# A change to a kernel

A Trainium2 kernel in raw Bass. Each change is traced through the code before it is run; then its result is given, and at the end why.

## The inputs

From the reference program:

~~~python
kernel_name = 'mk_sandwich_d4_jaxref_r8_2a1848'
~~~

The reference program's inputs, by name, type and shape:

~~~text
L0_attn_x: float32 [16, 256, 128]
L0_attn_v_first: float32 [8, 64, 128]
L0_attn_ln_pre_w: float32 [128]
L0_attn_ln_pre_b: float32 [128]
L0_attn_ln_attn_w: float32 [128]
L0_attn_ln_attn_b: float32 [128]
L0_attn_ln_ffn_w: float32 [128]
L0_attn_ln_ffn_b: float32 [128]
L0_attn_x_r: float32 [128]
L0_attn_x_w: float32 [128]
L0_attn_x_k: float32 [128]
L0_attn_x_v: float32 [128]
L0_attn_x_a: float32 [128]
L0_attn_x_g: float32 [128]
L0_attn_w0: float32 [128]
L0_attn_w1: float32 [128, 64]
L0_attn_w2: float32 [64, 128]
L0_attn_a0: float32 [128]
L0_attn_a1: float32 [128, 64]
L0_attn_a2: float32 [64, 128]
L0_attn_g1: float32 [128, 128]
L0_attn_g2: float32 [128, 128]
L0_attn_k_k: float32 [128]
L0_attn_k_a: float32 [128]
L0_attn_r_k: float32 [16, 8]
L0_attn_W_r: float32 [128, 128]
L0_attn_W_k: float32 [128, 128]
L0_attn_W_v: float32 [128, 128]
L0_attn_W_o: float32 [128, 128]
L0_attn_gn_w: float32 [128]
L0_attn_gn_b: float32 [128]
L0_attn_ffn_x_k: float32 [128]
L0_attn_W_ffn1: float32 [128, 512]
L0_attn_W_ffn2: float32 [512, 128]
L0_ffn_shared_w1: float32 [512, 128]
L0_ffn_shared_b1: float32 [512]
L0_ffn_shared_w2: float32 [128, 512]
L0_ffn_shared_b2: float32 [128]
L0_ffn_router_w: float32 [8, 128]
L0_ffn_router_b: float32 [8]
L0_ffn_spec_w1: float32 [8, 512, 128]
L0_ffn_spec_b1: float32 [8, 512]
L0_ffn_spec_w2: float32 [8, 128, 512]
L0_ffn_spec_b2: float32 [8, 128]
L1_attn_Wqkvg: float32 [512, 128]
L1_attn_bqkvg: float32 [512]
L1_attn_wave_frequency: float32 [16]
L1_attn_wave_damping: float32 [16]
L1_attn_wave_phase: float32 [16]
L1_attn_field_coupling: float32 [16, 16]
L1_attn_Wout: float32 [128, 128]
L1_attn_bout: float32 [128]
L1_ffn_wqkv: float32 [2, 128, 1536]
L1_ffn_q_scale: float32 [2, 64]
L1_ffn_k_scale: float32 [2, 64]
L1_ffn_wo: float32 [2, 512, 128]
L1_ffn_ln_g: float32 [2, 128]
L1_ffn_ln_b: float32 [2, 128]
L1_ffn_w1: float32 [2, 128, 682]
L1_ffn_b1: float32 [2, 682]
L1_ffn_w2: float32 [2, 341, 128]
L1_ffn_b2: float32 [2, 128]
L2_attn_W_in: float32 [128, 2320]
L2_attn_conv_w: float32 [256, 4]
L2_attn_conv_b: float32 [256]
L2_attn_delta_param: float32 [16]
L2_attn_W_gate: float32 [128, 256]
L2_attn_norm_w: float32 [256]
L2_attn_W_out: float32 [256, 128]
L2_ffn_gate_w: float32 [8, 128]
L2_ffn_w1: float32 [512, 8, 128]
L2_ffn_b1: float32 [8, 512]
L2_ffn_w2: float32 [128, 8, 512]
L2_ffn_b2: float32 [8, 128]
L3_attn_norm_scale: float32 [128]
L3_attn_w_in: float32 [128, 644]
L3_attn_conv_weight: float32 [4, 256]
L3_attn_conv_bias: float32 [256]
L3_attn_A_log: float32 [4]
L3_attn_dt_bias: float32 [4]
L3_attn_w_out: float32 [256, 128]
L3_ffn_ln1_weight: float32 [128]
L3_ffn_ln1_bias: float32 [128]
L3_ffn_ln2_weight: float32 [128]
L3_ffn_ln2_bias: float32 [128]
L3_ffn_qkv_weight: float32 [192, 128]
L3_ffn_proj_weight: float32 [128, 128]
L3_ffn_router_weight: float32 [128, 8]
L3_ffn_moe_w1: float32 [8, 128, 256]
L3_ffn_moe_w2: float32 [8, 256, 128]
~~~

## The kernel

This version passes the check below. Parts that the changes do not touch are left out, as marked.

~~~python
from contextlib import ExitStack
import numpy as np
import concourse.bass as bass
from concourse import mybir
F32 = mybir.dt.float32
BF16 = mybir.dt.bfloat16
ALU = mybir.AluOpType
ACT = mybir.ActivationFunctionType
AX = mybir.AxisListType
SEQS, SEQ, C = 16, 256, 128
P = 128
TILES = SEQS * SEQ // P
PAIRS = SEQS // 2
PT = 4
PN = PT * P
EPS = 1e-5
BIG = 1e30
class Core:
    def __init__(self, nc, ctx, dram):
        self.nc, self.ctx, self.dram = nc, ctx, dram
# ... lines 21 to 32 left out
        self.bank = [ctx.enter_context(nc.psum_tensor(f"bank{i}", [P, 512], F32)) for i in range(8)]
    def norm_buffers(self, name, rows, ctx=None):
        return [self.sb(f"{name}_parts", [P, rows, 6], ctx=ctx), self.sb(f"{name}_moments", [P, rows, 2], ctx=ctx),
                self.sb(f"{name}_rstd", [P, rows], ctx=ctx), self.sb(f"{name}_shifted", [P, rows], ctx=ctx)]
    def sb(self, name, shape, dtype=F32, ctx=None):
        return (ctx or self.ctx).enter_context(self.nc.sbuf_tensor(name, shape, dtype))
    def sem(self, name):
        handle = self.nc.alloc_semaphore(name)
        self.semaphores.append(handle)
        return handle
# ... lines 43 to 48 left out
        self.core, self.rows, self.eps = core, rows, eps
        self.parts, self.moments, self.rstd, self.shifted = buffers
# ... lines 51 to 73 left out
    def __init__(self, core, name, keep_rows, turned, last=False, bank=7):
        self.core, self.keep_rows, self.turned, self.last = core, keep_rows, turned, last
# ... lines 76 to 94 left out
        last = dve.tensor_tensor(x, x, core.branch[:], ALU.add)
# ... lines 96 to 132 left out
    nc, dram = core.nc, core.dram
# ... lines 134 to 228 left out
def moe_block(core, name, tail, shared, bias, normalised, chunks, capacity=None, source_t=None, base=None):
    nc, dram = core.nc, core.dram
    heads = EXPERTS + (1 if shared else 0)
# ... lines 232 to 234 left out
    with ExitStack() as ctx:
# ... lines 236 to 249 left out
        if capacity:
            earlier = core.sb(f"{name}_earlier", [P, P], ctx=ctx)
            ones = core.sb(f"{name}_ones", [P, P], ctx=ctx)
# ... lines 253 to 257 left out
        weights_in = core.sem(f"{name}_weights_in")
# ... lines 259 to 269 left out
        loads = 3 + (2 if bias else 0) + (1 if shared else 0) + (2 if capacity else 0)
# ... lines 271 to 282 left out
        def _(sp):
# ... lines 284 to 291 left out
            if capacity:
                sp.dma_start(earlier[:], dram["earlier"]).then_inc(weights_in, 16)
                sp.dma_start(ones[:], dram["ones"]).then_inc(weights_in, 16)
        @block.tensor
        def _(pe):
            pe.wait_ge(weights_in, 16 * loads)
# ... lines 298 to 361 left out
        def _(act):
            act.wait_ge(weights_in, 16 * loads)
            with act.Fori(0, PAIRS // 2) as m:
                for k in range(2):
                    act.wait_ge(logit_rows_up, m * 2 + k + 1)
                    act.wait_ge(logits_up, m * 2)
                    act.activation(logit_rows[:, k, :], rbank[k][0:EXPERTS, :], ACT.Identity,
                                   bias=router_b[:, 0:1] if shared else 0.0).then_inc(logit_rows_down, 1)
            act.wait_ge(exp_asked, 1)
            act.activation(weights[:], weights[:], ACT.Exp).then_inc(exp_done, 1)
            def pair(i, has_tail):
                for e in range(heads):
                    if (turn := slot_turn(i, e)) is not None:
                        act.wait_ge(out_up, turn)
                    for f in range(chunks):
                        n = e * chunks + f
                        act.wait_ge(hidden_up, i * per_pair + n + 1)
                        act.activation(hid[:, e % 2, f, :], hbank[n % 4][:], ACT.Gelu_apprx_tanh,
                                       bias=b1[:, n:n + 1] if bias else 0.0).then_inc(hidden_done, 1)
# ... lines 381 to 396 left out
        def _(dve):
# ... lines 398 to 405 left out
            if capacity:
                dve.sem_inc(picks_ready, 1)
                dve.wait_ge(weights_in, 16 * loads)
# ... lines 409 to 460 left out
class TurnedNorm:
    def __init__(self, core, name, ctx, bank, eps=None):
        self.core, self.bank = core, bank
        self.norm = Norm(core, name, PT, core.eps if eps is None else eps, core.norm_buffers(name, PT, ctx))
        self.rows = core.sb(f"{name}_rows", [P, PT, C], ctx=ctx)
        self.rows_ready, self.turned = core.sem(f"{name}_rows_ready"), core.sem(f"{name}_turned")
# ... lines 467 to 470 left out
    def dve_rows(self, dve, i, row_of):
        dve.wait_ge(self.turned, i)
# ... lines 473 to 475 left out
    def pe(self, pe, i):
# ... lines 477 to 480 left out
        last.then_inc(self.turned, 1)
    def act(self, act, i, out, scale, shift):
        act.wait_ge(self.turned, i + 1)
        return act.activation(out, self.bank[:], ACT.Identity, bias=shift, scale=scale).then_inc(self.taken, 1)
def attention_over_sequences(core):
    nc, dram = core.nc, core.dram
    HEADS, GROUPS, HD = 16, 4, 8
    PER = HEADS // GROUPS
    GW = (PER + 2) * HD
    LAGS = SEQS
    SCALE = float(1.0 / np.sqrt(HD).astype(np.float32))
    with ExitStack() as ctx:
        qkv = core.sb("attn_qkv", [P, TILES, GROUPS * GW], ctx=ctx)
        scores = core.sb("attn_scores", [P, TILES * HEADS, LAGS], ctx=ctx)
# ... lines 495 to 503 left out
        weights_in = core.sem("attn_weights_in")
# ... lines 505 to 558 left out
        with ExitStack() as inner:
# ... lines 560 to 598 left out
            def _(act):
                act.wait_ge(exp_asked, 1)
                act.activation(scores[:], scores[:], ACT.Exp).then_inc(exp_done, 1)
# ... lines 602 to 648 left out
        with ExitStack() as inner:
# ... lines 650 to 656 left out
            def _(dve):
                share_rows = share[:].rearrange("p (t h) -> p t h", h=HEADS)
                def scale(i):
# ... lines 660 to 721 left out
class Rms(Norm):
# ... lines 723 to 731 left out
    def scale(self, dve, turn, out_of, row_of):
# ... lines 733 to 736 left out
def ssm_block(core, name, tail, heads, mamba):
    nc, dram = core.nc, core.dram
    INNER, STATE, TAPS = 2 * C, 64, 4
# ... lines 740 to 742 left out
    bc_items = 2 if mamba else 2 * heads * STATE // P
    units = 2 * heads
    SPAN = 3 * P
    items = ([("turn_in", 0)] if mamba else []) + [("x", c) for c in range(CH)] + [("dt", 0)]
    bc_order = list(range(bc_items)) if mamba else [*range(bc_items // 2, bc_items), *range(bc_items // 2)]
    items += [("bc", b) for b in bc_order] + [("gate", g) for g in range(2)]
# ... lines 749 to 755 left out
    tail_at = (0, 2, 4, 6) if mamba else (1, 4, 7, 10)
    with ExitStack() as ctx:
        sb = lambda n, shape, dtype=F32: core.sb(f"{name}_{n}", shape, dtype, ctx=ctx)
        sem = lambda n: core.sem(f"{name}_{n}")
        wx, wdt = sb("wx", [P, INNER]), sb("wdt", [P, heads])
        wbc, wgate = sb("wbc", [P, bc_items, P if not mamba else STATE]), sb("wgate", [P, INNER])
# ... lines 762 to 768 stand in the diff
            x_rows = sb("x_rows", [P, PT, INNER])
# ... lines 770 to 776 stand in the diff
        gate = sb("gate", [P, PT, INNER])
        raw, bent, delta, logs, cum = (sb(n, [heads, PN]) for n in ("raw", "bent", "delta", "logs", "cum"))
        ones_dt = sb("ones_dt", [heads, SEQ])
        part16, parts = sb("part16", [heads, PN], BF16), sb("parts", [96, PN], BF16)
        decay, mixer = sb("decay", [P, 2, SPAN]), sb("mixer", [P, 2, SPAN])
# ... lines 782 to 785 left out
        if mamba:
            dt_rows, scores = sb("dt_rows", [P, PT, heads]), sb("scores", [P, SPAN])
# ... lines 788 to 796 left out
            rms = Rms(core, f"{name}_rms", PT, rms_eps, core.norm_buffers(f"{name}_rms", PT, ctx))
        weights_in, ready = sem("weights_in"), sem("ready")
        up = sem("work_up")
        down = [sem("work_down_even"), sem("work_down_odd")]
        padded_ready, conv_ready, x_bent = sem("padded_ready"), sem("conv_ready"), sem("x_bent")
# ... lines 802 to 813 stand in the diff
                w, i = late_items.index((kind, n)), i + 1
                if not (isinstance(i, int) and i == PAIRS):
                    w += LATE_AT
            elif isinstance(i, int) and i == 0:
                w = first_items.index((kind, n))
# ... lines 819 to 821 left out
            return i * W - len(late_items) + w, w % 2, i * (W // 2) - 1 + w // 2
        def wait_up(eng, i, kind, n):
            eng.wait_ge(up, place(i, kind, n)[0] + 1)
        @block.sync
        def _(sp):
# ... lines 827 to 834 stand in the diff
            pool.memset(ones_dt[:], 1.0)
            pool.memset(parts[:], 0.0)
            pool.memset(padded[:], 0.0)
            if not mamba:
# ... lines 839 to 860 left out
        def _(pe):
            pe.wait_ge(weights_in, 16 * loads)
            pe.wait_ge(folded, 1)
            source = in_rows[:]
            def run_item(i, kind, n):
                _, side, before = place(i, kind, n)
                if not (isinstance(before, int) and before < 1):
# ... lines 868 to 879 left out
                elif kind == "bc":
                    rows = STATE if mamba else P
# ... lines 882 to 919 left out
                last.then_inc(up, 1)
            def late_of(i):
                for kind, n in late_items:
                    run_item(i, kind, n)
# ... lines 924 to 961 stand in the diff
                    if h == 0 and not (isinstance(i, int) and j == 0):
                        pe.wait_ge(y_taken, i * 2 + j)
                    m = mixer[:, u % 2, :]
                    if not mamba:
                        c, k = divmod(h, EACH)
                        x = [x_wide[:, 2 * j + t, c, k * P:(k + 1) * P] for t in range(2)]
                        pe.matmul(ybank[:, c * SEQ:(c + 1) * SEQ], x[0], m[:, 0:SEQ], start=(k == 0), stop=False)
                        pe.matmul(ybank[:, c * SEQ + P:(c + 1) * SEQ], x[1], m[:, SEQ:SPAN], start=False,
                                  stop=(k == EACH - 1)).then_inc(y_up, 1)
                        return
                    at = [slice(t * INNER + h * HD, t * INNER + (h + 1) * HD) for t in range(2)]
# ... lines 973 to 975 left out
                    pe.matmul(ybank[:, at[1]], m[:, SEQ:SPAN], x[1], start=False, stop=True).then_inc(y_up, 1)
                if not mamba:
                    pe.wait_ge(staged, i + 1)
                for w, (kind, n) in enumerate(first_items[:-1]):
                    if w == LATE_AT and has_late:
                        late_of(i - 1)
                    item(kind, n)
                pe.wait_ge(parts_ready, i + 1)
# ... lines 984 to 993 stand in the diff
                    if u == tail_at[3] and has_late and tail.turned:
                        tail.pe(pe, i - 1)
            pair(0, False)
            with pe.Fori(1, PAIRS) as i:
                pair(i, True)
            late_of(PAIRS - 1)
            if tail.turned:
                tail.pe(pe, PAIRS - 1)
        @block.scalar
        def _(act):
            act.wait_ge(weights_in, 16 * loads)
# ... lines 1005 to 1007 left out
            if mamba:
                act.activation(head_cols[:, 1:2], head_cols[:, 1:2], ACT.Exp).then_inc(soft_ready, 1)
            def pair(i, has_late):
                def take(kind, n):
                    if has_late and (kind, n) == first_items[LATE_AT]:
# ... lines 1013 to 1016 left out
                if mamba:
                    bank, sign = take("turn_in", 0)
                    act.activation(in_t[:], bank[:], ACT.Identity, scale=cols[:, 0:1]).then_inc(sign, 1)
                for c in range(CH):
                    bank, sign = take("x", c)
                    act.wait_ge(conv_ready, i * CH)
                    ins = act.activation(padded[:, c, :, TAPS - 1:], bank[:].rearrange("p (j t) -> p j t", j=2),
                                         ACT.Identity)
                    ins.then_inc(sign, 1)
                act.drain()
                act.sem_inc(padded_ready, 1)
                bank, sign = take("dt", 0)
                act.wait_ge(parts_ready, i)
                act.activation(raw[:], bank[0:heads, :], ACT.Identity).then_inc(sign, 1)
                act.drain()
                act.activation(bent[:], raw[:], ACT.Abs, bias=head_cols[:, 0:1])
# ... lines 1033 to 1035 left out
                act.activation(bent[:], bent[:], ACT.Exp, scale=-1.0)
                act.drain()
                act.activation(bent[:], bent[:], ACT.Ln, bias=1.0)
                act.drain()
                act.sem_inc(raw_ready, 1)
                for b in bc_order:
                    if not mamba and b < bc_items // 2 and b % 2:
                        continue
                    bank, sign = take("bc", b)
                    rows = STATE if mamba else P
                    if b == bc_order[0]:
                        act.wait_ge(scores_up, i * (2 if mamba else units))
                    if mamba:
                        act.activation(bc[0:rows, b, :], bank[0:rows, :], ACT.Identity).then_inc(sign, 1)
# ... lines 1050 to 1060 stand in the diff
                    act.activation(gate[:].rearrange("p t c -> p (t c)")[:, g * PN:(g + 1) * PN], bank[:],
                                   ACT.Silu if mamba else ACT.Sigmoid).then_inc(sign, 1)
                for c in range(CH):
# ... lines 1064 to 1080 stand in the diff
            def late_of(i):
                turned_y(i, 1)
                if not mamba:
                    act.drain()
                    act.sem_inc(summed, 1)
# ... lines 1086 to 1102 left out
            pair(0, False)
            with act.Fori(1, PAIRS) as i:
                pair(i, True)
            late_of(PAIRS - 1)
            if tail.turned:
# ... lines 1108 to 1115 stand in the diff
                dve.wait_ge(soft_ready, 1)
                dve.tensor_scalar(head_cols[:, 1:2], head_cols[:, 1:2], -1.0, None, ALU.mult)
            else:
                for c in range(CH):
                    dve.tensor_scalar(wout[:, c, :], wout[:, c, :], cols[:, c:c + 1], None, ALU.mult)
            dve.drain()
            dve.sem_inc(folded, 1)
            def used(i):
                if not (isinstance(i, int) and i == 0):
                    wait_up(dve, i - 1, "turn_x", CH - 1)
            def take_gated(i, j):
                dve.wait_ge(y_up, i * units + (j + 1) * heads)
# ... lines 1128 to 1131 left out
                else:
                    at = slice(j * SEQ, (j + 1) * SEQ)
# ... lines 1134 to 1138 left out
            def take_out(i):
# ... lines 1140 to 1142 left out
                else:
                    rms.scale(dve, i, lambda r: core.branch[:, r, :], lambda r: core.branch[:, r, :])
                dve.drain()
            def pair(i, has_late):
                if mamba:
                    rms.find_moments(dve, lambda r: core.normed[:, i * PT + r, :])
                    used(i)
                    rms.scale(dve, i, lambda r: scaled[:, r, :],
# ... lines 1151 to 1154 left out
                if has_late:
                    take_gated(i - 1, 1)
                dve.wait_ge(padded_ready, i + 1)
                for k in range(TAPS):
                    for c in range(CH):
                        tap = taps[:, c, k:k + 1]
                        shifted = padded[:, c, :, k:k + SEQ]
                        if k == 0:
                            ins = dve.tensor_scalar(conv[:, c], shifted, tap, taps[:, c, TAPS:TAPS + 1],
                                                    ALU.mult, ALU.add)
                        else:
                            ins = dve.scalar_tensor_tensor(conv[:, c], shifted, tap, conv[:, c], ALU.mult, ALU.add)
                        if k == TAPS - 1:
                            ins.then_inc(conv_ready, 1)
                    dve.drain()
                dve.wait_ge(raw_ready, i + 1)
                dve.wait_ge(y_up, i * units)
# ... lines 1172 to 1180 left out
                for j in range(2):
                    at = slice(j * SEQ, (j + 1) * SEQ)
                    dve.tensor_tensor_scan(cum[:, at], ones_dt[:], logs[:, at], 0.0, ALU.mult, ALU.add)
                dve.drain()
                for part in range(3):
                    dve.tensor_copy(part16[:], cum[:])
                    dve.drain()
                    dve.tensor_copy(parts[32 * part:32 * part + heads, :], part16[:])
                    if part < 2:
# ... lines 1190 to 1198 left out
                if not mamba:
                    dve.wait_ge(scores_up, i * units)
                    for b in range(1, bc_items // 2, 2):
                        _, w, _ = place(i, "bc", b)
                        wait_up(dve, i, "bc", b)
                        dve.tensor_copy(b_rows[:, b, :], work[w][:]).then_inc(down[w], 1)
                for c in range(CH):
# ... lines 1206 to 1210 left out
                    if mamba:
                        for t in range(PT):
                            each = heads // CH
                            ins = dve.tensor_tensor(out[:, t].rearrange("p (h d) -> p h d", d=HD),
                                                    bank[:, t].rearrange("p (h d) -> p h d", d=HD),
                                                    dt_rows[:, t, c * each:(c + 1) * each].unsqueeze(2).broadcast_to(
                                                        [P, each, HD]), ALU.mult)
                    else:
                        out = x_wide[:, :, c].rearrange("p t (h k) -> p t h k", k=P + HD)[:, :, :, 0:HD]
                        ins = dve.tensor_copy(out, bank.rearrange("p t (h d) -> p t h d", d=HD))
                    ins.then_inc(down[w], 1)
                for u in range(units):
                    j, h = divmod(u, heads)
                    n = i * units + u
                    if not mamba:
                        dve.wait_ge(scores_up, n + 1)
# ... lines 1227 to 1244 stand in the diff
                        if u == tail_at[0]:
                            take_out(i - 1)
                            tail.dve_branch(dve, i - 1)
                        elif u == tail_at[1]:
                            tail.dve_stream(dve, i - 1)
                        elif u == tail_at[2]:
# ... lines 1251 to 1257 left out
def local_layer(core, layer, tail):
    nc, dram = core.nc, core.dram
    name = f"local{layer}"
    HEADS, HD = 8, 64
    INNER = HEADS * HD
    CH = INNER // P
    HID = int(C * 4 * 2 / 3)
    FC = -(-HID // P)
    HALF = C // 2
    WINDOWS = SEQ // 64
# ... lines 1268 to 1273 left out
    def live(s):
        return not isinstance(s, int) or 0 <= s < SEQS
    def frame_items(s):
        return [[item for item in slot if live(s + ahead_of[item])] for slot in frame_slots]
    def frame_base(s):
        if isinstance(s, int):
# ... lines 1280 to 1288 left out
    def occurs(kind, step):
        return not isinstance(step, int) or 0 <= step - pairs_back[kind] < PAIRS
    def items_at(items, step):
        return [kind for kind in items if occurs(kind, step)]
    def taken_before(items, step):
        if isinstance(step, int):
# ... lines 1295 to 1303 left out
    with ExitStack() as ctx:
        sb = lambda n, shape, dtype=F32: core.sb(f"{name}_{n}", shape, dtype, ctx=ctx)
        sem = lambda n: core.sem(f"{name}_{n}")
# ... lines 1307 to 1310 left out
        ident16, masks = sb("ident16", [P, P], BF16), sb("masks", [P, WINDOWS * P], BF16)
# ... lines 1312 to 1327 left out
        weights_in, tables_ready = sem("weights_in"), sem("tables_ready")
# ... lines 1329 to 1333 left out
        scores_up, peaked, exp_done, probs_done = sem("scores_up"), sem("peaked"), sem("exp_done"), sem("probs_done")
# ... lines 1335 to 1340 left out
        loads = 9
# ... lines 1342 to 1369 left out
        def _(sp):
            for to, what in ((wqkv, "wqkv"), (wo, "wo"), (w1, "w1"), (w2, "w2"), (cols, "cols")):
                sp.dma_start(to[:], dram[f"{name}_{what}"]).then_inc(weights_in, 16)
# ... lines 1373 to 1375 left out
            sp.dma_start(ident16[:], dram["identity16"]).then_inc(weights_in, 16)
            sp.dma_start(masks[:], dram["window"]).then_inc(weights_in, 16)
        @block.tensor
        def _(pe):
            pe.wait_ge(weights_in, 16 * loads)
            def item(s, j, what):
# ... lines 1382 to 1386 left out
                if what[0] in "mv":
                    m = int(what[1])
                    t, part = (m, 2) if what[0] == "v" else divmod(m, 2)
# ... lines 1390 to 1392 left out
                else:
                    t, part = divmod(int(what[1]), 2)
                    pe.wait_ge(rotated, of * 4 + 2 * t + part + 1)
# ... lines 1396 to 1399 left out
            def scores(i, u):
# ... lines 1401 to 1414 left out
                last.then_inc(scores_up, 1)
# ... lines 1416 to 1507 left out
        def _(act):
            act.wait_ge(weights_in, 16 * loads)
            act.wait_ge(tables_ready, 1)
            def take(s, j, what):
# ... lines 1512 to 1515 left out
                if what[0] == "v":
                    t = int(what[1])
                    low = slice(64, P) if t == 0 else slice(0, 64)
# ... lines 1519 to 1523 left out
                elif what[0] == "m":
                    m = int(what[1])
                    t, part = divmod(m, 2)
# ... lines 1527 to 1533 left out
                else:
                    t = int(what[1]) // 2
                    rows = bank[:].rearrange("p (c w k) -> p c w k", c=CH, w=2)
                    for half in range(2):
                        low = slice(half * HD, (half + 1) * HD)
# ... lines 1539 to 1543 left out
            def probabilities(i, u):
# ... lines 1545 to 1547 left out
                for w in range(WINDOWS):
                    last = act.activation(probs[:, u % 2, w, :], sbank[u % 2][:, w * P:(w + 1) * P], ACT.Exp,
                                          bias=peak[:, u % 2, w:w + 1], accum_out=total[:, u % 2, w:w + 1])
# ... lines 1551 to 1554 left out
            def take_mixed(i, u):
# ... lines 1556 to 1558 left out
                for half in range(2):
                    low = slice(half * HD, (half + 1) * HD)
# ... lines 1561 to 1564 left out
            def late(step, u, point):
# ... lines 1566 to 1578 left out
                if kind == "turn_z":
                    act.activation(z_t[:], bank[:], ACT.Identity, bias=cols[:, 1:2],
                                   scale=cols[:, 0:1]).then_inc(down, 1)
# ... lines 1582 to 1584 left out
                else:
                    c = int(kind[1])
                    k = widths[c]
                    act.activation(bent[0:k, c, :], bank[0:k, :], ACT.Identity,
                                   bias=cols[0:k, 2 + FC + c:3 + FC + c]).then_inc(down, 1)
# ... lines 1590 to 1630 left out
        def _(pool):
# ... lines 1632 to 1634 left out
            def other_half(s, j, m):
                t, part = divmod(m, 2)
# ... lines 1637 to 1639 left out
                pool.tensor_tensor(
                    turned_part[:, m % 2, :].rearrange("p (h s d) -> p h s d", s=2, d=HD // 2), rows,
                    sines.broadcast_to([P, HEADS, 2, HD // 2]), ALU.mult).then_inc(part_ready, 1)
            def scale(s, j, m):
                pool.wait_ge(sized, s * 4 + m + 1)
                part = size[:, j, m // 2, m % 2, :]
                pool.tensor_tensor(part, part, half_powers[:], ALU.pow).then_inc(scaled, 1)
# ... lines 1647 to 1678 left out
        def _(dve):
# ... lines 1680 to 1682 left out
            dve.wait_ge(weights_in, 16 * loads)
# ... lines 1684 to 1694 left out
            def sum_squares(s, j, m):
                dve.wait_ge(squared, s * 4 + m + 1)
                part = size[:, j, m // 2, m % 2, :]
                dve.tensor_reduce(part, squares[:, m % 2, :].rearrange("p (h d) -> p h d", d=HD), AX.X, ALU.add)
                dve.drain()
                dve.tensor_scalar(part, part, 1e-24, None, ALU.max).then_inc(sized, 1)
            def rotate(s, j, m):
                t, part = divmod(m, 2)
# ... lines 1703 to 1713 left out
            def peak_of(i, u):
                dve.wait_ge(scores_up, i * UNITS + u + 1)
# ... lines 1716 to 1804 left out
def wave_block(core, tail):
    nc, dram = core.nc, core.dram
    name = "wave"
    HEADS = 16
# ... lines 1809 to 1815 left out
    with ExitStack() as ctx:
        sb = lambda n, shape, dtype=F32: core.sb(f"{name}_{n}", shape, dtype, ctx=ctx)
        sem = lambda n: core.sem(f"{name}_{n}")
# ... lines 1819 to 1821 left out
        spread, same = sb("spread", [HEADS, P]), sb("same", [P, P])
# ... lines 1823 to 1832 left out
        weights_in, params_in = sem("weights_in"), sem("params_in")
# ... lines 1834 to 1839 left out
        staged_ready, turned, wave_t_ready = sem("staged_ready"), sem("turned"), sem("wave_t_ready")
        coupled, mixed_ready, out_up, out_taken = sem("coupled"), sem("mixed_ready"), sem("out_up"), sem("out_taken")
        loads = 6
# ... lines 1843 to 1852 left out
        def _(sp):
# ... lines 1854 to 1856 left out
            for to, what in ((w, "w"), (cols, "cols"), (spread, "spread"), (same, "same"), (wout, "wout"),
                             (bout, "bout")):
                sp.dma_start(to[:], dram[f"wave_{what}"]).then_inc(weights_in, 16)
# ... lines 1860 to 1865 left out
        def _(act):
# ... lines 1867 to 1871 left out
            act.activation(stat[:, 0:1], stat[:, 0:1], ACT.Ln, bias=1.0).then_inc(exp_done, 1)
# ... lines 1873 to 1878 left out
            act.wait_ge(weights_in, 16 * loads)
            with act.Fori(0, PAIRS) as i:
                for part in range(2):
                    act.wait_ge(up, i * 4 + part + 1)
# ... lines 1883 to 1898 left out
            def pair(i, has_tail, has_next):
                act.wait_ge(turned, i + 1)
# ... lines 1901 to 1912 left out
        def _(pe):
            pe.wait_ge(weights_in, 16 * loads)
# ... lines 1915 to 1941 left out
            def pair(i, has_tail):
# ... lines 1943 to 1946 left out
                last.then_inc(turned, 1)
# ... lines 1948 to 1970 left out
        def _(dve):
# ... lines 1972 to 2003 left out
            dve.tensor_copy(coupling_wide[:], coupling[:].unsqueeze(2).broadcast_to([HEADS, HEADS, HD])).then_inc(
# ... lines 2005 to 2011 left out
            dve.wait_ge(weights_in, 16 * loads)
# ... lines 2013 to 2066 left out
    nc, dram = core.nc, core.dram
# ... lines 2068 to 2080 left out
        sb = lambda n, shape, dtype=F32, c=ctx: core.sb(f"{name}_{n}", shape, dtype, ctx=c)
        sem = lambda n: core.sem(f"{name}_{n}")
        heads = sb("heads", [P, 3, P])
# ... lines 2084 to 2093 left out
def rwkv_arrays(core, sem, heads, heads_in, kept, arrays, GROUPS, HALF, DECAY):
    nc, dram = core.nc, core.dram
    name = "rwkv"
    with ExitStack() as inner:
# ... lines 2098 to 2100 left out
        rows, pre_rows = attn.rows, isb("pre_rows", [P, 2, C])
        cols = isb("cols", [P, 13])
        wide = isb("wide", [P, 5, C])
        low = isb("low", [P, 2, C // 2])
# ... lines 2105 to 2110 left out
        decay = [isb(f"decay{s}", [P, PN]) for s in range(2)]
# ... lines 2112 to 2119 left out
        weights_in = sem("weights_in")
# ... lines 2121 to 2149 left out
        def _(sp):
            sp.dma_start(heads[:], dram["rwkv_heads"]).then_inc(heads_in, 16)
            for to, what in ((cols, "cols"), (wide, "wide"), (low, "low"), (high, "high")):
                sp.dma_start(to[:], dram[f"rwkv_{what}"]).then_inc(weights_in, 16)
# ... lines 2154 to 2169 left out
        def _(pe):
# ... lines 2171 to 2180 left out
            def pair(i, s, has_last=True, has_next=True):
                pe.wait_ge(mix_ready, i + 1)
                for w, kind in enumerate(items):
# ... lines 2184 to 2197 left out
                    else:
                        part = ("r", "k", "v", "g1").index(kind)
# ... lines 2200 to 2219 left out
        def _(act):
# ... lines 2221 to 2226 left out
            def pair(i):
# ... lines 2228 to 2274 left out
                act.activation(lengths[:], lengths[:], ACT.Exp, scale=-0.5).then_inc(lengths_ready, 1)
# ... lines 2276 to 2408 left out
def rwkv_scan(core, sem, arrays, mixed_out, out_sent, x_back, x_dram):
# ... lines 2410 to 2415 left out
    CK = 8
    BLOCKS = STEPS // CK
    OUT = 4
    with ExitStack() as inner:
# ... lines 2420 to 2434 left out
        def _(act):
            def stage(m):
# ... lines 2437 to 2443 left out
                def spread(out, array):
                    for h in range(PH):
                        act.activation(out[:, :, h * HD * HD:(h + 1) * HD * HD].rearrange("p c (i j) -> p c i j", j=HD),
                                       array[:, h * HD:(h + 1) * HD, :].rearrange("p j c -> p c j").unsqueeze(2)
                                       .broadcast_to([P, CK, HD, HD]), ACT.Identity)
# ... lines 2449 to 2472 left out
        def _(sp):
            for o in range(BLOCKS // OUT):
                sp.wait_ge(taken, (o + 1) * OUT)
                width = OUT * 2 * CK
# ... lines 2477 to 2480 left out
            for half in out_sent:
                sp.wait_ge(half, 16 * (BLOCKS // OUT // 2))
# ... lines 2483 to 2524 left out
        def _(pool):
            def add(c, slot, k):
# ... lines 2527 to 2532 left out
                pool.tensor_tensor(out.rearrange("p (a i) j -> p a i j", i=HD),
                                   v.rearrange("p (a i) o -> p a i o", i=HD).broadcast_to(shape),
                                   key.broadcast_to(shape), ALU.mult).then_inc(added_ready, 1)
# ... lines 2536 to 2579 left out
def rwkv_out(core, tail, heads, kept, mixed_out, x_back):
    nc, dram = core.nc, core.dram
    name = "rwkv"
    HC = 4
    with ExitStack() as inner:
# ... lines 2585 to 2590 left out
        spread, gated = isb("spread", [P, PN]), isb("gated", [P, PN])
        padded, delta, mix = isb("padded2", [P, 2, SEQ + 1]), isb("delta2", [P, 2, SEQ]), isb("mix2", [P, 2, SEQ])
        relu, hidden = isb("relu", [P, HC, PN]), isb("hidden", [P, HC, PN])
        weights_in, own_in, gate_in = sem2(core, "weights_in"), sem2(core, "own_in"), sem2(core, "gate_in")
# ... lines 2595 to 2603 left out
        def _(sp):
            for to, what in ((cols, "out_cols"), (wo, "wo"), (w1, "w1"), (w2, "w2")):
                sp.dma_start(to[:], dram[f"rwkv_{what}"]).then_inc(weights_in, 16)
# ... lines 2607 to 2616 left out
        def _(pe):
# ... lines 2618 to 2622 left out
            def variance(i):
                pe.wait_ge(squared, i + 1)
                pe.matmul(core.bank[0][:], heads[:, 2, :], spread[:], start=True, stop=True).then_inc(spread_up, 1)
# ... lines 2626 to 2662 left out
        def _(act):
            act.wait_ge(weights_in, 64)
            def square(i):
                act.wait_ge(centred_ready, i + 1)
                act.activation(spread[:], extra[:], ACT.Square).then_inc(squared, 1)
# ... lines 2668 to 2670 left out
                act.activation(spread[:], spread[:], ACT.Exp, scale=-0.5).then_inc(rooted, 1)
            def pair(i, has_tail, has_next=True):
# ... lines 2673 to 2680 left out
                for f in range(HC):
                    act.wait_ge(hidden_up, i * HC + f + 1)
                    act.activation(relu[:, f, :], core.bank[2 + f][:], ACT.Relu).then_inc(relu_done, 1)
# ... lines 2684 to 2777 left out
def build(nc, dram, out, blocks=("rwkv", "moe0", "wave", "local", "ssm", "moe2", "mamba", "attn3")):
    with ExitStack() as ctx:
# ... lines 2780 to 2793 left out
        if "local" in blocks:
            local_layer(core, 0, None)
            core.end_of_block()
            local_layer(core, 1, Tail(core, "local1", keep_rows=False, turned=True))
            core.end_of_block()
        if "ssm" in blocks:
            ssm_block(core, "ssm", Tail(core, "ssm", keep_rows=False, turned=True), 16, False)
            core.end_of_block()
        if "moe2" in blocks:
            moe_block(core, "moe2", Tail(core, "moe2", keep_rows=True, turned=False), shared=False, bias=True,
                      normalised=False, chunks=4)
            core.end_of_block()
        if "mamba" in blocks:
            ssm_block(core, "mamba", Tail(core, "mamba", keep_rows=True, turned=False), 4, True)
            core.end_of_block()
        if "attn3" in blocks:
            attention_over_sequences(core)
            core.end_of_block()
            moe_block(core, "moe3", Tail(core, "moe3", keep_rows=False, turned=False, last=True), shared=False,
                      bias=False, normalised=True, chunks=2, capacity=capacity, base=core.normed)
# ... lines 2814 to 2820 left out
def arrange(inputs):
# ... lines 2822 to 2824 left out
    out = {
        "identity": np.eye(P, dtype=np.float32),
        "earlier": (t[:, None] < t[None, :]).astype(np.float32),
        "ones": np.ones((P, P), np.float32),
# ... lines 2829 to 2846 left out
    def columns(*names):
        return np.stack([a[n].reshape(-1) for n in names], axis=1)
# ... lines 2849 to 2851 left out
    def ssm(name, w_in, wx, wbc, wgate, wdt, w_out, taps, conv_b, heads, cols, head_cols):
# ... lines 2853 to 2855 left out
        out[f"{name}_wout"] = w_out.reshape(inner // P, P, C).transpose(1, 0, 2)
        out[f"{name}_taps"] = np.concatenate([taps, conv_b[:, None]], axis=1).reshape(inner // P, P, 5).transpose(1, 0, 2)
        out[f"{name}_cols"], out[f"{name}_head_cols"] = cols, head_cols
        row = np.arange(96)
        mine = ((row % 32)[:, None] == np.arange(heads)[None, :])
# ... lines 2861 to 2867 stand in the diff
        np.stack([a["L2_attn_delta_param"]] * 2, axis=1))
    w_in, ns = a["L3_attn_w_in"], a["L3_attn_norm_scale"]
    ssm("mamba", w_in, slice(256, 512), w_in[:, 516:644].reshape(P, 2, 64), w_in[:, 0:256], slice(512, 516),
        a["L3_attn_w_out"], a["L3_attn_conv_weight"].T, a["L3_attn_conv_bias"], 4, np.stack([ns, ns], axis=1),
        np.stack([a["L3_attn_dt_bias"], a["L3_attn_A_log"]], axis=1))
    hd, f32 = 64, np.float32
    half = np.arange(0, hd, 2, dtype=f32)
    pos = np.arange(SEQ, dtype=f32)
    freqs = pos[:, None] * (f32(1.0) / f32(10000.0) ** (half / f32(hd)))[None, :]
    freqs = np.concatenate([freqs, freqs], axis=1)
    base = (half + f32(0.4 * hd)) / f32(1.4 * hd)
    scale = base[None, :] ** ((pos - SEQ // 2) / f32(32.0))[:, None]
    scale = np.concatenate([scale, scale], axis=1)
    sign = np.where(np.arange(hd) < hd // 2, f32(-1.0), f32(1.0))
    tabs = np.stack([np.stack([np.cos(freqs) * scale * f32(8.0), np.sin(freqs) * sign * scale * f32(8.0)]),
                     np.stack([np.cos(freqs) / scale, np.sin(freqs) * sign / scale])])
    out["rotary"] = tabs.reshape(2, 2, 2, P, hd).transpose(3, 0, 2, 1, 4).astype(f32)
    gaps = []
    for w, (low, high) in enumerate(((0, 1), (0, 1), (2, 1), (2, 3))):
        key = np.concatenate([64 * low + np.arange(64), 64 * high + np.arange(64)])
        gaps.append((64 * w + t % 64)[:, None] - key[None, :])
    gap = np.concatenate(gaps, axis=1)
    out["window"] = np.where((gap >= 0) & (gap <= 64), 0.0, -BIG).astype(bf16)
    hid = a["L1_ffn_w2"].shape[1]
    fc = -(-hid // P)
    def padded(v):
        return np.concatenate([v, np.zeros((*v.shape[:-1], fc * P - hid), v.dtype)], axis=-1)
    for l in range(2):
# ... lines 2896 to 2898 left out
        both = np.stack([padded(w1[:, :hid]), padded(w1[:, hid:])])
        out[f"local{l}_w1"] = both.reshape(2, C, fc, P).transpose(1, 2, 0, 3)
        out[f"local{l}_w2"] = padded(a["L1_ffn_w2"][l].T).reshape(C, fc, P).transpose(2, 1, 0)
        out[f"local{l}_cols"] = np.concatenate(
            [a["L1_ffn_ln_g"][l][:, None], a["L1_ffn_ln_b"][l][:, None], padded(b1[:hid]).reshape(fc, P).T,
             padded(b1[hid:]).reshape(fc, P).T, a["L1_ffn_b2"][l][:, None]], axis=1)
        own = np.stack([a["L1_ffn_q_scale"][l], a["L1_ffn_k_scale"][l]])
        other = np.concatenate([own[:, hd // 2:], own[:, :hd // 2]], axis=1)
        out[f"local{l}_scales"] = np.stack([own, other], axis=1).reshape(-1)
    out["wave_params"] = np.stack([a["L1_attn_wave_frequency"], a["L1_attn_wave_damping"],
                                   a["L1_attn_wave_phase"], a["L1_attn_wave_phase"]], axis=1)
    out["wave_time"] = np.broadcast_to(pos[None], (16, SEQ))
# ... lines 2911 to 2915 left out
    out["wave_spread"] = (np.arange(16)[:, None] == head[None, :]).astype(f32)
    out["wave_same"] = (channel[:, None] == channel[None, :]).astype(f32)
# ... lines 2918 to 2921 left out
    out["rwkv_wide"] = np.stack([L("W_r"), L("W_k"), L("W_v"), L("g1"), L("g2")], axis=1)
    out["rwkv_low"] = np.stack([L("w1"), L("a1")], axis=1)
    out["rwkv_high"] = np.stack([L("w2"), L("a2")], axis=1)
    same_head = (head[:, None] == head[None, :]).astype(f32)
    out["rwkv_heads"] = np.stack([same_head, np.where(same_head > 0, L("r_k").reshape(-1)[:, None], f32(0.0)),
                                  np.where(same_head > 0, f32(0.125), f32(0.0))], axis=1)
    out["rwkv_out_cols"] = np.concatenate(
        [columns("L0_attn_ln_ffn_w", "L0_attn_ln_ffn_b", "L0_attn_ffn_x_k", "L0_attn_gn_w"), np.full((C, 1), 0.00064, f32)],
        axis=1)
# ... lines 2931 to 2939 left out
    arrays, dram = {}, {}
    for name, array in arrange(inputs).items():
        arrays[f"in_{name}_dram"] = array
        dram[name] = nc.dram_tensor(f"in_{name}_dram", array.shape, mybir.dt.from_np(array.dtype),
                                    kind="ExternalInput").ap()
# ... lines 2945 to 2948 left out
~~~

## The check

Each version is built for the chip and then run in the instruction-level simulator with its race detector on. The run must end, and the outputs must be finite and agree with the reference within bounds. A version can fail by a data race, a semaphore race, a deadlock, NaN or inf, wrong values, a read of memory that it has not written, or a refusal by the build. The simulator fills memory that was never written with NaN and refuses most reads of bytes that still belong to an earlier tile.

## Change 1, to the kernel above

~~~diff
--- before.py
+++ after.py
@@ -762,7 +762,7 @@
         wout, taps, cols = sb("wout", [P, CH, C]), sb("taps", [P, CH, TAPS + 1]), sb("cols", [P, CH])
         head_cols = sb("head_cols", [heads, 2])
         pick, unpick = sb("pick", [96, heads, P], BF16), sb("unpick", [96, heads], BF16)
-        ident16, future = sb("ident16", [P, P], BF16), sb("future", [P, P], BF16)
+        causal, shifts = sb("causal", [P, 3, P]), sb("shifts", [P, PT, heads])
         padded = sb("padded", [P, CH, 2, SEQ + TAPS - 1])
         conv = sb("conv", [P, CH, 2, SEQ])
         if mamba:
@@ -770,7 +770,7 @@
             bc = sb("bc", [P, bc_items, PN])
         else:
             x_wide = sb("x_wide", [P, PT, CH, EACH * (P + HD)])
-            b_rows, c_rows = sb("b_rows", [P, bc_items // 2, PN]), sb("c_rows", [P, 2, bc_items // 2, PN])
+            b_rows, c_rows = sb("b_rows", [P, bc_items // 2, PN]), sb("c_rows", [P, bc_items // 2, PN])
             squares, sums, shares = sb("squares", [P, CH, 2, SEQ]), sb("sums", [P, PT]), sb("shares", [P, PT])
             ones_col = sb("ones_col", [P, 1])
             summed = sem("summed")
@@ -802,12 +802,13 @@
         raw_ready, soft_ready, parts_ready = sem("raw_ready"), sem("soft_ready"), sem("parts_ready")
         delta_ready = sem("delta_ready")
         decay_up, decay_done = sem("decay_up"), sem("decay_done")
+        shifts_up, shifts_taken = sem("shifts_up"), sem("shifts_taken")
         scores_up, scores_taken = sem("scores_up"), sem("scores_taken")
         mixer_done, y_up, y_taken = sem("mixer_done"), sem("y_up"), sem("y_taken")
         out_stored = sem("out_stored")
         gated_ready, folded, squared = sem("gated_ready"), sem("folded"), sem("squared")
         dbank, gbank, ybank, work = core.bank[0:2], core.bank[2:4], core.bank[4], core.bank[5:7]
-        loads = 12
+        loads = 11
         block = ctx.enter_context(nc.Block())
         def place(i, kind, n):
             if (kind, n) in late_items:
@@ -827,8 +828,7 @@
             for to, what in ((wx, "wx"), (wdt, "wdt"), (wbc, "wbc"), (wgate, "wgate"), (wout, "wout"), (taps, "taps"),
                              (cols, "cols"), (head_cols, "head_cols"), (pick, "pick"), (unpick, "unpick"),):
                 sp.dma_start(to[:], dram[f"{name}_{what}"]).then_inc(weights_in, 16)
-            sp.dma_start(ident16[:], dram["identity16"]).then_inc(weights_in, 16)
-            sp.dma_start(future[:], dram["future"]).then_inc(weights_in, 16)
+            sp.dma_start(causal[:], dram["causal"]).then_inc(weights_in, 16)
         @block.gpsimd
         def _(pool):
             pool.memset(rms_eps[:], 1e-6 if mamba else 1.1920928955078125e-07)
@@ -924,38 +924,42 @@
             def pair(i, has_late):
                 def item(kind, n):
                     run_item(i, kind, n)
-                def unit(u):
+                def spread(u):
                     j, h = divmod(u, heads)
                     n = i * units + u
-                    s = [j * SEQ, j * SEQ + P]
-                    bank = dbank[u % 2]
                     if not (isinstance(i, int) and u < 2):
                         pe.wait_ge(decay_done, n - 1)
-                    for col, rows, width in ((0, s[0], SEQ), (SEQ, s[1], P)):
-                        pe.matmul(bank[:, col:col + width], pick[:, h, :], parts[:, rows:rows + width],
-                                  start=True, stop=False)
-                        pe.matmul(bank[:, col:col + width], parts[:, rows:rows + P],
-                                  unpick[:, h:h + 1].broadcast_to([96, width]), start=False, stop=False)
-                        last = pe.matmul(bank[:, col:col + P], ident16[:], future[:], start=False, stop=True)
-                    last.then_inc(decay_up, 1)
-                    if mamba and h:
-                        return
-                    if mamba:
-                        b, c = bc[0:STATE, 0, :], bc[0:STATE, 1, :]
-                        turn_no = i * 2 + j
-                        skip = isinstance(i, int) and j < 1
-                        need = turn_no
-                        gb = gbank[0]
-                    else:
-                        b, c = b_rows[:, h // 2, :], c_rows[:, h % 2, h // 2, :]
-                        skip = isinstance(i, int) and u < 2
-                        need = n - 1
-                        gb = gbank[u % 2]
-                    if not skip:
-                        pe.wait_ge(scores_taken, need)
+                    if u == 1:
+                        pe.wait_ge(shifts_taken, i + 1)
+                    pe.matmul(dbank[u % 2][:, 0:SEQ], pick[:, h, :], parts[:, j * SEQ:(j + 1) * SEQ], start=True,
+                              stop=True).then_inc(decay_up, 1)
+                def score(j, b, c, gb):
+                    s = [j * SEQ, j * SEQ + P]
                     pe.matmul(gb[:, 0:SEQ], b[:, s[0]:s[0] + P], c[:, s[0]:s[0] + SEQ], start=True, stop=True)
                     pe.matmul(gb[:, SEQ:SPAN], b[:, s[1]:s[1] + P], c[:, s[1]:s[1] + P], start=True,
                               stop=True).then_inc(scores_up, 1)
+                def unit(u):
+                    spread(u)
+                    if u % heads:
+                        return
+                    turn_no = i * 2 + u // heads
+                    if not (isinstance(i, int) and u < heads):
+                        pe.wait_ge(scores_taken, turn_no)
+                    score(u // heads, bc[0:STATE, 0, :], bc[0:STATE, 1, :], gbank[0])
+                def two_units(u):
+                    spread(u)
+                    spread(u + 1)
+                    j, h = divmod(u, heads)
+                    s = [j * SEQ, j * SEQ + P]
+                    for part, (to, rows, width) in enumerate(((0, s[0], SEQ), (SEQ, s[1], P))):
+                        for k in range(2):
+                            if part == 0 and not (isinstance(i, int) and u < 2):
+                                pe.wait_ge(scores_taken, i * units + u + k - 1)
+                            low = slice(k * STATE, (k + 1) * STATE)
+                            last = pe.matmul(gbank[k][:, to:to + width], b_rows[low, h // 2, rows:rows + P],
+                                             c_rows[low, h // 2, rows:rows + width], start=True, stop=True)
+                            if part:
+                                last.then_inc(scores_up, 1)
                 def mix(u):
                     j, h = divmod(u, heads)
                     pe.wait_ge(mixer_done, i * units + u + 1)
@@ -984,10 +988,21 @@
                 for kind, n in first_items[-3:-1]:
                     _, side, before = place(i, kind, n)
                     pe.wait_ge(down[side], before + 1)
-                unit(0)
+                if not (isinstance(i, int) and i == 0):
+                    pe.wait_ge(decay_done, i * units)
+                for t in range(PT):
+                    last = pe.matmul(dbank[1][:, t * heads:(t + 1) * heads], parts[:, t * P:(t + 1) * P], unpick[:],
+                                     start=True, stop=True)
+                last.then_inc(shifts_up, 1)
+                if mamba:
+                    unit(0)
+                else:
+                    two_units(0)
                 for u in range(units):
-                    if u + 1 < units:
+                    if mamba and u + 1 < units:
                         unit(u + 1)
+                    if not mamba and u % 2 == 0 and u + 2 < units:
+                        two_units(u + 2)
                     if u == heads + (0 if mamba else 3):
                         item("turn_y", 0)
                     mix(u)
@@ -1050,11 +1065,7 @@
                     elif b < bc_items // 2:
                         act.activation(b_rows[:, b, :], bank[:], ACT.Identity).then_inc(sign, 1)
                     else:
-                        for half in range(2):
-                            low = slice(half * STATE, (half + 1) * STATE)
-                            act.activation(c_rows[low, half, b - bc_items // 2, :], bank[low, :], ACT.Identity)
-                        act.drain()
-                        act.sem_inc(sign, 1)
+                        act.activation(c_rows[:, b - bc_items // 2, :], bank[:], ACT.Identity).then_inc(sign, 1)
                 for g in range(2):
                     bank, sign = take("gate", g)
                     act.wait_ge(y_taken, 2 * i)
@@ -1064,17 +1075,25 @@
                     act.wait_ge(conv_ready, i * CH + c + 1)
                     flat = conv[:, c].rearrange("p j t -> p (j t)")
                     act.activation(flat, flat, ACT.Silu).then_inc(x_bent, 1)
+                act.wait_ge(shifts_up, i + 1)
+                act.activation(shifts[:].rearrange("p t h -> p (t h)"), dbank[1][:, 0:PT * heads], ACT.Identity)
+                act.drain()
+                act.sem_inc(shifts_taken, 1)
                 for u in range(units):
                     n = i * units + u
+                    j, h = divmod(u, heads)
                     act.wait_ge(decay_up, n + 1)
                     if not (isinstance(i, int) and u < 2):
                         act.wait_ge(mixer_done, n - 1)
-                    act.activation(decay[:, u % 2, :], dbank[u % 2][:, 0:SPAN], ACT.Exp).then_inc(decay_done, 1)
+                    act.activation(decay[:, u % 2, 0:SEQ], dbank[u % 2][:, 0:SEQ], ACT.Exp,
+                                   bias=shifts[:, 2 * j, h:h + 1])
+                    act.activation(decay[:, u % 2, SEQ:SPAN], dbank[u % 2][:, P:SEQ], ACT.Exp,
+                                   bias=shifts[:, 2 * j + 1, h:h + 1]).then_inc(decay_done, 1)
                     if u == heads + 1 and not mamba:
                         square(i, 0)
                     if u == heads + (1 if mamba else 4):
                         turned_y(i, 0)
-                    if u == tail_at[3] and has_late and tail.turned:
+                    if u == tail_at[3] + (0 if mamba else 2) and has_late and tail.turned:
                         tail.act(act, i - 1)
                 if not mamba:
                     square(i, 1)
@@ -1108,8 +1127,6 @@
                 tail.act(act, PAIRS - 1)
         @block.vector
         def _(dve):
-            if not mamba:
-                dve.memset(c_rows[:], 0.0)
             dve.wait_ge(weights_in, 16 * loads)
             dve.wait_ge(ready, 1)
             if mamba:
@@ -1227,18 +1244,21 @@
                         scored = gbank[u % 2][:, 0:SPAN]
                     elif h == 0:
                         dve.wait_ge(scores_up, i * 2 + j + 1)
-                        dve.tensor_copy(scores[:], gbank[0][:, 0:SPAN]).then_inc(scores_taken, 1)
+                        dve.tensor_tensor(scores[:], gbank[0][:, 0:SPAN], causal[:].rearrange("p k t -> p (k t)"),
+                                          ALU.mult).then_inc(scores_taken, 1)
                         dve.drain()
                     if mamba:
                         scored = scores[:]
                     dve.wait_ge(decay_done, n + 1)
                     if u >= 2:
                         dve.wait_ge(y_up, n - 1)
-                    ins = dve.tensor_tensor(mixer[:, u % 2, :], decay[:, u % 2, :], scored, ALU.mult)
-                    ins.then_inc(mixer_done, 1)
+                    ins = dve.scalar_tensor_tensor(mixer[:, u % 2, :], decay[:, u % 2, :], 1.0, scored, ALU.min, ALU.mult)
                     if not mamba:
                         dve.drain()
                         dve.sem_inc(scores_taken, 1)
+                        on_time = mixer[:, u % 2, :].rearrange("p (k t) -> p k t", t=P)[:, 0::2, :]
+                        ins = dve.tensor_tensor(on_time, on_time, causal[:, 0::2, :], ALU.mult)
+                    ins.then_inc(mixer_done, 1)
                     if u == heads - 1:
                         take_gated(i, 0)
                     if has_late:
@@ -2861,7 +2881,8 @@
         out[f"{name}_pick"] = np.broadcast_to(mine[:, :, None], (96, heads, P)).astype(bf16)
         out[f"{name}_unpick"] = (-mine.astype(np.float32)).astype(bf16)
     out["identity16"] = np.eye(P, dtype=bf16)
-    out["future"] = np.where(t[:, None] <= t[None, :], 0.0, -BIG).astype(bf16)
+    on_time = (t[:, None] <= t[None, :]).astype(np.float32)
+    out["causal"] = np.stack([on_time, np.ones((P, P), np.float32), on_time], axis=1)
     w_in, nw = a["L2_attn_W_in"], a["L2_attn_norm_w"]
     ssm("ssm", w_in, slice(0, 256), w_in[:, 256:2304].reshape(P, 16, P), a["L2_attn_W_gate"], slice(2304, 2320),
         a["L2_attn_W_out"], a["L2_attn_conv_w"], a["L2_attn_conv_b"], 16, nw.reshape(2, P).T,
~~~

### Trace

1. The hunks in order.
- Buffers: `ident16`, `future` become `causal` [P,3,P] and `shifts` [P,PT,heads] in fp32.
- `c_rows` loses its half axis.
- New semaphores `shifts_up`, `shifts_taken`; `loads` 12 to 11.
- The sync queue loads `causal` in place of two tensors.
- PE: `unit` is split into `spread`, `score`, `unit` (mamba) and `two_units` (ssm). Banks are dbank[0..1] and gbank[0..1].
- PE: four shift matmuls into dbank[1]; the ssm lookahead now moves in pairs.
- ACT: `c_rows` is one write with an attached increment.
- ACT: a copy of shifts, two Exp per unit with bias, `tail.act` two units later for ssm.
- DVE: the `c_rows` memset goes; mamba scores are masked; `min` then `mult`; ssm masks the mixer in place.
- Host: `causal` array.

2. Loads and space. The tuple in the sync loop has wx, wdt, wbc, wgate, wout, taps, cols, head_cols, pick, unpick: ten. With `causal` that is 11, which matches `loads = 11`. Space: 512 B leave and 1536 + at most 256 B come, while ssm `c_rows` falls from 32 KiB to 16 KiB per partition. No overflow arises.

3. Who writes the new bytes. `causal` comes by DMA; DVE has `dve.wait_ge(weights_in, 16 * loads)` before its first use. `shifts` is written by ACT, then `act.drain()`, then read as bias on ACT. The read after write on one engine is closed by the drain. Are the old zeros of `c_rows` still needed? The matmul now takes only rows `low` of both operands, so the other half is never multiplied. One ACT write covers all 128 partitions of each `c_rows` item.

4. Shift algebra. `parts[:, t*P:(t+1)*P]` is [96,128] and `unpick[:]` [96,heads]. The output is [128,heads] = -cum at token t*128+p, for head h. All three bf16 parts are summed, since rows 32*part+h carry -1. The spread gives cum[j*256+t] on every partition. The first Exp covers columns 0:256 with bias `shifts[:, 2*j]`; the second takes columns 128:256 with bias `shifts[:, 2*j + 1]`. These are the old two blocks of the exponent without the mask. Each bias is a [128,1] fp32 SBUF operand, and the two PSUM spans are inside the 256 columns written. Four `start=True` groups share one bank. The Trainium skill's PSUM page says a first matmul clears bits, not data, and nothing accumulates here, so earlier columns survive.

5. Bank dbank[1]. Can a shift matmul of pair i hit an Exp read of pair i-1? `pe.wait_ge(decay_done, i * units)` demands every earlier Exp. Can spread(1) overwrite the shifts before ACT has read them? `if u == 1: pe.wait_ge(shifts_taken, i + 1)` stands before it. For i=0 that is 1, for i=7 it is 8. ACT waits `shifts_up` i+1, incremented on the fourth matmul. Spread(0) goes to dbank[0], a different bank from the one ACT reads.

6. Two Exp writes with one increment on the second. DVE waits `decay_done` n+1. ACT is a strict FIFO by the skill's PSUM page, and an attached increment fires on completion, so the first, older write is done as well. PE's reuse of the bank after `decay_done` n-1 rests on the same order. For the `decay` slot, ACT waits `mixer_done` n-1, hence unit n-2's multiply has been read; in ssm the increment moves to the still later mask instruction.

7. ssm scores. For u=0: k=0 uses partitions 0:64 and gbank[0]; k=1 uses 64:128 and gbank[1]. Different row tiles of one tiling mode may run together, and two in one bank and quadrant would collide. Here each row tile has its own bank. The sequence is bank 0, bank 1, bank 0, bank 1. Head u+k reads item h//2 with half k, the old selection. `scores_up` rises once per unit, k=0 first; matmuls complete in program order, so value n+1 means unit n. For reuse, unit n waits `scores_taken` n-1, so n-2 has been taken, and DVE increments only after `dve.drain()` behind the PSUM read. At i=0, u=2: k=0 waits 1, k=1 waits 2, as needed.

8. Does pair lookahead deadlock? PE at u=0 issues two_units(2), needing decay_done 2 and scores_taken 2, so DVE unit 1 must finish before mix(0). DVE unit 1 has no `y_up` wait in the loop (u < 2). A middle trip: at u=14, two_units(16) needs DVE unit 15. That unit waits `y_up` 14 (mix 0..13), already issued. DVE releases `scores_taken` for 15 before `take_gated(i, 0)`, which waits `y_up` 16; PE then does mix(14), mix(15). At u=16, two_units(18) needs DVE unit 17, which waits `y_up` 16: met. At the last pair, u=28 issues two_units(30), and u=30 issues nothing, as 32 is not below 32. For i=1, two_units(0) waits scores_taken 31 and 32, both released in the previous pair.

9. ACT side work. `turned_y(i, 0)` comes after Exp 20. PE issues `turn_y` at u=19 after two_units(20) at u=18, which needs Exp 19 only. At u=20, two_units(22) needs Exp 21, after turned_y; turn_y is already issued. For the tail: PE runs `tail.pe` after mix(10), behind two_units(12), which needs Exp 11. Were `tail.act` still after Exp 10, ACT would wait for tail.pe while PE waits for Exp 11, a cycle. The diff puts it at `tail_at[3] + 2` = 12, and Exp 12's spread is issued before tail.pe. This cycle is broken. The DVE tail step bodies are left out, so nothing is inferred from them.

10. mamba. `unit` keeps one-unit lookahead. Turn 0 of pair 0 skips, turn 1 waits scores_taken 1, and for pair i they wait 2i and 2i+1. DVE masks scores once per turn, and drains before use. The tensor_tensor has one PSUM input.

11. DVE product. (decay min 1.0) * scored, with only `scored` possibly in PSUM: legal by the one-PSUM-input rule. Causal entries have exponent at most 0 up to rounding, so the clamp keeps them. In ssm the drain precedes the in-place mask on k = 0 and 2; block k=1 has s<128≤t and is wholly causal. The view is [P,2,P] for all three operands, and `mixer_done` is on the last write.

12. Overflow. Non-causal entries have positive exponents up to 127 steps of decay. Could Exp give inf? With steps near 0.7 the sum nears 88, and larger rates pass it. An inf in `decay` becomes 1.0 under `ALU.min` before any multiply, so inf*0 never occurs. Outputs stay finite. Whether the values reach inf, and whether an intermediate inf in SBUF is refused, is not settled by the printed lines; this stays an open risk.

13. Host side. `on_time[s,t]` = s<=t stacked on axis 1 gives [s,k,t], matching partition = source token. The type is float32, like the buffer.

14. Weighing. No certain fault was found. The riskiest new access is the reuse of dbank[1] for shifts, closed by `pe.wait_ge(shifts_taken, i + 1)`; the riskiest order is the pair lookahead against the tail, closed by the shift to unit 12. The remaining doubt is an intermediate inf from the unmasked Exp. The forecast is a pass.

Verdict before the run: it passes the check (chance of passing: 77 in 100).

### Result

The version produced NaN or inf.

~~~text
NonfiniteError: dt.float32@bank1_set:[[512, 128], [1, 256]]_acted has 33 nonfinite elements, 0.1007080078125%
~~~

## Trying a fix

Step 12 left this open: the message's 33 nonfinite elements come from the first `Exp` over `dbank[1]`, whose access is `[[512, 128], [1, 256]]`, before `ALU.min` can clamp. A repair can bound the exponent at zero before `Exp`; `Relu` of its negation does so on ACT without the PE masks.

~~~diff
--- before.py
+++ after.py
@@ -1077,5 +1077,6 @@
                     act.activation(flat, flat, ACT.Silu).then_inc(x_bent, 1)
                 act.wait_ge(shifts_up, i + 1)
-                act.activation(shifts[:].rearrange("p t h -> p (t h)"), dbank[1][:, 0:PT * heads], ACT.Identity)
+                act.activation(shifts[:].rearrange("p t h -> p (t h)"), dbank[1][:, 0:PT * heads], ACT.Identity,
+                               scale=-1.0)
                 act.drain()
                 act.sem_inc(shifts_taken, 1)
@@ -1086,8 +1087,10 @@
                     if not (isinstance(i, int) and u < 2):
                         act.wait_ge(mixer_done, n - 1)
-                    act.activation(decay[:, u % 2, 0:SEQ], dbank[u % 2][:, 0:SEQ], ACT.Exp,
-                                   bias=shifts[:, 2 * j, h:h + 1])
-                    act.activation(decay[:, u % 2, SEQ:SPAN], dbank[u % 2][:, P:SEQ], ACT.Exp,
-                                   bias=shifts[:, 2 * j + 1, h:h + 1]).then_inc(decay_done, 1)
+                    act.activation(decay[:, u % 2, 0:SEQ], dbank[u % 2][:, 0:SEQ], ACT.Relu,
+                                   bias=shifts[:, 2 * j, h:h + 1], scale=-1.0)
+                    act.activation(decay[:, u % 2, SEQ:SPAN], dbank[u % 2][:, P:SEQ], ACT.Relu,
+                                   bias=shifts[:, 2 * j + 1, h:h + 1], scale=-1.0)
+                    act.drain()
+                    act.activation(decay[:, u % 2, :], decay[:, u % 2, :], ACT.Exp, scale=-1.0).then_inc(decay_done, 1)
                     if u == heads + 1 and not mamba:
                         square(i, 0)
~~~

`shifts` now holds plus cum, so `Relu` yields the negated exponent floored at zero and `Exp` with scale -1.0 never exceeds one. Causal entries keep their value up to rounding. The drain orders both `Relu` writes before the in-place `Exp`, and `decay_done` still rises once per unit. No space or count changes. The remaining doubt is a hidden fault in the pair lookahead, the left-out tail steps or the in-place mask. Chance of passing: 88 in 100.

The patched version passed the check.

The run confirms that the bounded exponent removes the nonfinite result and that `decay_done` still balances; the patched version was not run on a chip. It cures the overflow where it arises and keeps the shift and spread scheme. It gives up freeing the `dbank` bank directly after its PSUM reads: the release follows a drain and a third activation. `ALU.min` with 1.0 is now redundant, since the new `Exp` results are already bounded; it could go.

## Why change 1 failed

The check fails a version for "NaN or inf", and the run showed that it applies this to an ACT result before DVE reads it. An fp32 exp is infinite above about 88.7. Before the change, `ident16[:], future[:]` added -BIG to the entries with t < s in PSUM, so the `Exp` met no large positive exponent.

On a chip, likely only the checker objects. By the code, `min` with 1.0 precedes every multiply, so an inf would become 1 and the causal zeros would remove it; not run. If so, the patch leaves the outputs on a chip the same up to rounding, and what it removes is the intermediate inf that the check refuses.

The trace in hindsight. Step 12 reached the place and left it: "An inf in `decay` becomes 1.0 under `ALU.min` before any multiply" and "Outputs stay finite". That argument protects only the output. The check's words do not say outright that an intermediate inf is refused, so calling that open was fair; the run settled it. Step 14 then weighed the open risk as less than a pass.

The printed code showed the exposure. The removed `future` term was the only bound on the exponent, and the added `ALU.min` with 1.0 suggests that values above 1 were expected. How large they get depends on the inputs, which are not printed, so before the run the code alone made the overflow likely rather than provable; step 12's own 127 steps at about 0.7 already come near 88.

Step 6 rested the completion of the first Exp on ACT's strict FIFO queue. In the patched version a drain and a single Exp replace that pair.

The patched version ran to the end, so the pair lookahead of step 8 and the tail order of step 9 held in the simulator.

To carry over. When a mask moves from before an Exp to after it, bound the exponent of the entries that the mask used to hide, wherever it can grow large enough to overflow. A later `min` or a multiply by zero does not help where the check judges intermediate results.
